# A change to a kernel

A Trainium2 kernel in raw Bass. Each change is traced through the code before it is run; then its result is given, and at the end why.

## The inputs

From the reference program:

~~~python
kernel_name = 'mk_perceiver_d1_seqx_r2_0d6eca'
~~~

The reference program's inputs, by name, type and shape:

~~~text
x: float32 [1, 256, 512]
ctx_1024: float32 [1, 25088, 512]
L0_xattn_Wq: float32 [512, 512]
L0_xattn_bq: float32 [512]
L0_xattn_Wk: float32 [512, 512]
L0_xattn_bk: float32 [512]
L0_xattn_Wv: float32 [512, 512]
L0_xattn_bv: float32 [512]
L0_attn_w_in: float32 [1536, 512]
L0_attn_kernel_offsets: float32 [16, 16]
L0_attn_kernel_amplitudes: float32 [16, 16]
L0_attn_kernel_sharpness: float32 [16, 16]
L0_ffn_Wg: float32 [512, 8]
L0_ffn_W1: float32 [8, 512, 1024]
L0_ffn_W2: float32 [8, 512, 1024]
L0_ffn_W3: float32 [8, 1024, 512]
~~~

## The kernel

This version passes the check below. Parts that the changes do not touch are left out, as marked.

~~~python
import math
from contextlib import ExitStack
import concourse.bass as bass
from concourse import mybir
ALU = mybir.AluOpType
ACT = mybir.ActivationFunctionType
F16 = mybir.dt.float16
F32 = mybir.dt.float32
I32 = mybir.dt.int32
AX = mybir.AxisListType.X
P = 128
D = 512
DT = D // P
T = 256
S = 25088
CH = 512
NCH = S // CH
HC = CH // 2
NB = 8
DK = 64
# ... lines 21 to 23 left out
Q, K, V = range(3)
# ... lines 25 to 28 left out
NG = NB // 2
PV_LAG = 2
UNITS = 7
QUARTER = 256
EPS = 1e-5
H2 = 16
HD = D // H2
# ... lines 36 to 38 left out
PIECE = 256
# ... lines 40 to 42 left out
LAST = NCH - 1
HH_SCALE = 64.0
NR = E - 1
# ... lines 46 to 52 left out
def exists(c, n, count=NCH):
    return not isinstance(c, int) or 0 <= c + n < count
def after(c, n, least=0):
    return not isinstance(c, int) or c + n >= least
def back(c, u, lag, per=NG):
    return (c, u - lag) if u >= lag else (c - 1, u - lag + per)
# ... lines 59 to 91 left out
def layer(nc, x, ctxt, wq, wk, wv, bv, cols, w_in_dram, wg, w1, w2, w3, out):
    with ExitStack() as ctx:
        def sb(name, shape, dt, stack=ctx):
            return stack.enter_context(nc.sbuf_tensor(name, shape, dt))
# ... lines 96 to 99 left out
        tisa_dram = nc.dram_tensor("tisa_scores", (H2, 2, T), F32, kind="Internal")
# ... lines 101 to 114 left out
        o_acc = sb("o_acc", [P, 2, 2, 4, DK], F32)
        l_acc = sb("l_acc", [P, 2 * NB], F32)
        nmax = [sb(f"nmax{i}", [P, 2 * NB], F32) for i in range(2)]
        lsum = [sb(f"lsum{i}", [P, 2 * NB], F32) for i in range(2)]
        dmax = sb("dmax", [P, 2 * NB], F32)
        alpha = sb("alpha", [P, 2 * NB], F32)
        cmax = sb("cmax", [P, 2, 4], F32)
        nabs = sb("nabs", [P, 2], F32)
        tsel = sb("tsel", [P, 2, H2], F32)
        cross = ExitStack()
        ctx_f = [sb(f"ctx_f{i}", [P, DT, CH], F32, cross) for i in range(2)]
        t_f = sb("t_f", [P, 4, 2, QUARTER], F32, cross)
        ctx_s = [[sb(f"ctx_s{i}{k}", [P, 7, 2, QUARTER], F16, cross) for k in range(2)] for i in range(2)]
# ... lines 128 to 133 stand in the diff
        setup = ExitStack()
        w_f = [sb(f"w_f{i}", [P, DT, D], F32, setup) for i in range(3)]
        sum_f = [sb(f"sum_f{i}", [P, 4, 2, QUARTER], F32, setup) for i in range(2)]
        q_f = sb("q_f", [P, DT, T], F32, setup)
        setup.close()
        prob = sb("prob", [P, 2, 4 * HC], F32, cross)
        p_s = sb("p_s", [P, 2, 2, 4 * HC], F16, cross)
        pt_s = sb("pt_s", [P, NG, 2, 8, P], F16, cross)
        tisa_e = sb("tisa_e", [P, 2, 2 * T], F32, cross)
        rel = sb("rel", [P, 2 * T], F32, cross)
        reli = sb("reli", [P, 2 * T], I32, cross)
        cross.close()
        w_in = ExitStack()
        w_in_f = [sb(f"w_in_f{i}", [P, DT, D], F32, w_in) for i in range(3)]
        w_in_s = [None, None, None]
        w_in_s[V] = [sb(f"w_in_s{V}{k}", [P, DT, D], F16, w_in) for k in range(2)]
# ... lines 150 to 154 left out
        for i in (Q, K):
            w_in_s[i] = [sb(f"w_in_s{i}{k}", [P, DT, D], F16, itself) for k in range(2)]
        tisa = sb("tisa", [P, H2, 3, P], F32, itself)
# ... lines 158 to 173 left out
        which = sb("which", [P, NR], F32)
# ... lines 175 to 216 left out
        ps_proj, ps_s, ps_o = psum("ps_proj", 4), psum("ps_s", 2), psum("ps_o", 2)
        turned_p = [sem(f"turned_p{g}") for g in range(NG)]
# ... lines 219 to 232 left out
        tisa_summed, tisa_out = sem("tisa_summed"), sem("tisa_out")
# ... lines 234 to 239 left out
        unit_done, seeded, m5_done, u4_done, c22_done = sem("unit_done"), sem("seeded"), sem("m5_done"), sem("u4_done"), sem("c22_done")
        block_high, block_low = sem("block_high"), sem("block_low")
        s_done, cmax_done, nmax_done, exp_done = sem("s_done"), sem("cmax_done"), sem("nmax_done"), sem("exp_done")
        p_high, p_low, pv_done = sem("p_high"), sem("p_low"), sem("pv_done")
        dmax_done, alpha_done, scaled, added = sem("dmax_done"), sem("alpha_done"), sem("scaled"), sem("added")
# ... lines 245 to 255 left out
        xt_done, picked, weight_split = sem("xt_done"), sem("picked"), sem("weight_split")
        gathered, gat_high, gat_low = sem("gathered"), sem("gat_high"), sem("gat_low")
        y_high, scattered, stream_step = sem("y_high"), sem("scattered"), sem("stream_step")
        hg_done, silu_done, hh_done, hh_high, hh_low = sem("hg_done"), sem("silu_done"), sem("hh_done"), sem("hh_high"), sem("hh_low")
# ... lines 260 to 272 stand in the diff
            return k_s[1][0][:, 2 * m + kk, :].rearrange("p (t k) -> p t k", t=2)
        PLAIN = ((0, 3), (1, 2))
        def out_k(kk, odd, i, j):
# ... lines 276 to 282 stand in the diff
        def cross_steps(eng, step):
            for c in (-1, 0, 1):
                step(c, c % 2)
            with eng.Fori(2, LOOP_END - 1, 2) as r:
# ... lines 287 to 304 left out
        def _(sp):
            def load_chunk(k, odd):
                src = ctxt[k] if isinstance(k, int) else ctxt[bass.ds(k, 1)].rearrange("a p t c -> p (a t) c")
# ... lines 308 to 318 left out
            def turn_p(c, g):
                if after(c, -1):
                    sp.wait_ge(pv_done, NG * (c - 1) + g + 1)
                    sp.sem_inc(may_turn, 1)
                for k, split in enumerate((p_high, p_low)):
                    sp.wait_ge(split, NG * c + g + 1)
                    sp.sem_inc(may_turn, 1)
                    sp.dma_start_transpose(pt_s[:, g, k, :, :], p_s[:, g % 2, k, :]).then_inc(turned_p[g], 16)
            def step(c, odd):
                for g in range(NG):
# ... lines 329 to 338 left out
                    if isinstance(c, int) and (c, g) == (LAST, 1):
                        sp.wait_ge(tisa_out, 1)
                        sp.dma_start(tisa_dram.ap().rearrange("h o m -> h (o m)"),
                                     reli[0:H2, :].bitcast(F32)).then_inc(tisa_stored, 16)
# ... lines 343 to 350 left out
            sp.wait_ge(added, 2 * NCH)
# ... lines 352 to 384 left out
        def _(pool):
            pool.memset(ident[:, :], 0.0).then_inc(pool_step, 1)
            pool.memset(tsel[:, :, :], 1.0).then_inc(pool_step, 1)
# ... lines 388 to 390 left out
            pool.affine_select(out=tsel[:, :, :], in_=tsel[:, :, :], compare_op=ALU.is_ge, fill=0.0, base=0,
                               pattern=[[P, 2], [-K2, H2]], channel_multiplier=1).then_inc(pool_step, 1)
            pool.wait_ge(pool_step, 3)
            pool.affine_select(out=tsel[:, :, :], in_=tsel[:, :, :], compare_op=ALU.is_ge, fill=0.0, base=K2 - 1,
                               pattern=[[-P, 2], [K2, H2]], channel_multiplier=-1).then_inc(sel_ready, 1)
# ... lines 396 to 427 left out
            def weight_sums(m):
# ... lines 429 to 436 left out
                pool.tensor_tensor(out=s1, in0=a21, in1=a22, op=ALU.add).then_inc(s_sum[m], 1)
# ... lines 438 to 442 left out
            def rescale(c, half, odd):
# ... lines 444 to 446 left out
                if after(c, -1):
                    pool.wait_ge(added, n - 1)
                else:
                    pool.wait_ge(state_ready, 1)
                acc = o_acc[:, half, :, :, :].rearrange("p r u d -> p (r u) d")
# ... lines 452 to 456 left out
                pool.tensor_tensor(out=l_acc[:, cols], in0=l_acc[:, cols], in1=lsum[odd][:, cols],
                                   op=ALU.add).then_inc(scaled, 1)
            def step_max(c, half, odd):
                cols = slice(NB * half, NB * half + NB)
                n = 2 * c + half
                pool.wait_ge(nmax_done, NG * c + 2 * half + 2)
# ... lines 463 to 520 left out
        def _(act):
# ... lines 522 to 526 left out
            def ctx_highs(k, odd, half):
                if half == 0:
                    act.wait_ge(ctx_loaded[odd], 8 * k + (16 - 8 * odd))
                    act.activation(ctx_s[odd][0][:, 0:2, :, :].rearrange("p b t k -> p (b t) k"), ctx_f[odd][:, :, 0:QUARTER],
# ... lines 531 to 536 stand in the diff
            def weight_high(m, half):
                w, high = w_f[1 + m], (wk_s, wv_s)[m][0]
                if m:
                    act.wait_ge(wv_loaded, 16)
                else:
                    act.wait_ge(wk_loaded[half], 16)
                if half == 0:
                    act.activation(high[:, 0, :, :], w[:, 0:2, 0:QUARTER], ACT.Copy, scale=W_SCALE).then_inc(w_high, 1)
                    act.activation(a21_s(m, 0), w[:, 0:2, QUARTER:D], ACT.Copy, scale=W_SCALE).then_inc(w_high, 1)
                else:
                    for t in range(2):
                        ins = act.activation(high[:, 1:3, t, :], w[:, 2 + t, :].rearrange("p (i d) -> p i d", i=2), ACT.Copy,
                                             scale=W_SCALE)
                    ins.then_inc(w_high, 1)
            def first_high(half):
                act.wait_ge(ctx_loaded[0] if half else first_loaded, 16)
                for j in range(2):
                    ins = act.activation(ctx_s[0][0][:, PLAIN[half][j], :, :],
                                         ctx_f[0][:, 2 * half:2 * half + 2, j * QUARTER:(j + 1) * QUARTER], ACT.Copy)
                ins.then_inc(ctx_high, 1)
            def plain_highs(h, g):
                act.wait_ge(unit_done, 4 * h + g + 1)
                if h == 0:
                    ins = act.activation(k_s[0][0][:, g, :], ps_proj[:, g, :], ACT.Identity, bias=bk_s[:, g:g + 1])
                else:
                    ins = act.activation(v_s[0][0][:, g, :], ps_proj[:, g, :], ACT.Copy)
                ins.then_inc(block_high, 1)
            def weight_sum_highs(m):
                high = (wk_s, wv_s)[m][0]
                for n in range(2):
                    act.wait_ge(s_sum[m], 3 + n)
                    act.activation(high[:, 3 + 2 * n:5 + 2 * n, :, :], sum_f[m][:, 2 * n:2 * n + 2, :, :], ACT.Copy,
                                   scale=W_SCALE).then_inc(w_high, 1)
            def seed(k, h):
                g = 2 * k + h
                act.wait_ge(unit_done, units_through(g) + 1)
                act.wait_ge(block_low, 4 * g - 1)
                a, b = half_bank(bank(h, 0)), half_bank(bank(h, 1))
                if h == 0:
                    for t in range(2):
                        ins = act.activation(b[:, t, :], a[:, t, :], ACT.Identity, bias=bk_s[:, 2 + t:3 + t])
                else:
                    ins = act.activation(b, a, ACT.Copy)
                ins.then_inc(seeded, 1)
            def copy_m5(k, h):
                g = 2 * k + h
# ... lines 583 to 592 stand in the diff
                    act.wait_ge(unit_done, units_through(g) + {C11: 4, C12: 6, C21: 7}[which])
                if h == 1:
                    ins = act.activation(out_v(0, odd, i, j), ps, ACT.Copy)
                elif which == C11:
                    for t in range(2):
                        ins = act.activation(out_k(0, odd, i, j)[:, t, :], ps[:, t, :], ACT.Identity, bias=bk_s[:, t:t + 1])
                else:
                    ins = act.activation(out_k(0, odd, i, j), ps, ACT.Copy)
                ins.then_inc(block_high, 1)
            def alphas(c, half):
                n = 2 * c + half
                cols = slice(NB * half, NB * half + NB)
                act.wait_ge(dmax_done, n + 1)
                if after(c, -1):
                    act.wait_ge(scaled, n - 1)
                act.activation(alpha[:, cols], dmax[:, cols], ACT.Exp).then_inc(alpha_done, 1)
            def exps(c, g, odd):
                act.wait_ge(nmax_done, NG * c + g + 1)
                if g % 2 == 0 and after(c, -2):
                    act.wait_ge(scaled, 2 * (c - 2) + g // 2 + 1)
                for b in range(2):
# ... lines 614 to 620 stand in the diff
                act.wait_ge(exp_done, NG * c + g + 1)
                fc, fg = back(c, g, 2)
                if exists(fc, 0):
                    act.wait_ge(turned_p[fg], 32 * fc + 32)
                act.activation(p_s[:, g % 2, 0, :], prob[:, g % 2, :], ACT.Copy, scale=P_SCALE).then_inc(p_high, 1)
            def w_in_highs(i, half):
                act.wait_ge(w_in_loaded[i], 16)
                act.activation(w_in_s[i][0][:, 2 * half:2 * half + 2, :], w_in_f[i][:, 2 * half:2 * half + 2, :], ACT.Copy,
                               scale=FW_SCALE).then_inc(w_in_high[i], 1)
            def step(c, odd):
                for h in range(2):
                    strassen = exists(c, 1) and after(c, 0)
                    if exists(c, h) and after(c, h - 1):
                        block_highs(c + h, 1 - h, C21, odd if h == 0 else 1 - odd)
                    if not after(c, 0):
# ... lines 636 to 662 stand in the diff
                    if isinstance(c, int) and c == NCH - 2:
                        if h == 0:
                            act.wait_ge(ctx_low, UNITS * NCH)
                            act.dma_start(w_in_f[V][:, :, :], w_in_dram[V]).then_inc(w_in_loaded[V], 16)
                            act.wait_ge(unit_done, units_through(2 * LAST))
                        w_in_highs(K, h)
                    if isinstance(c, int) and c == LOOP_END + 1:
                        act.wait_ge(tisa_arg, h + 1)
                        act.activation(tisa_e[:, h, :], tisa_e[:, h, :], ACT.Exp).then_inc(tisa_exp, 1)
# ... lines 672 to 684 left out
            def x_highs(i):
                for r in range(2):
                    act.wait_ge(ln_turned, 2 * i + r + 1)
                    act.activation(x_s[0][:, :, r * P:(r + 1) * P], ps_s[:, r, :].rearrange("p (t c) -> p t c", t=DT),
                                   ACT.Copy).then_inc(x_high, 1)
            def kq_highs(e):
                act.wait_ge(kq_done, e + 1)
                act.activation(kq_s[0][:, e, :, :].rearrange("p i c -> p (i c)"), KQ_BANK[e], ACT.Copy,
                               scale=A_SCALE / FW_SCALE).then_inc(kq_high, 1)
            def v2_highs(r):
                act.wait_ge(v2_done, r + 1)
                act.activation(v2_s[0][:, r * D:(r + 1) * D], ps_o[:, r, :], ACT.Copy, scale=A_SCALE / FW_SCALE).then_inc(v2_high, 1)
            def exps2(p):
# ... lines 698 to 702 left out
                act.activation(nmax2[:, 1, p % 2, :], nmax2[:, 0, p % 2, :], ACT.Identity, bias=shift[:, :]).then_inc(nmax2_done, 1)
# ... lines 704 to 706 left out
                for j in range(2):
                    for r in range(2):
                        slot = 2 * (p % 2) + j
                        ins = act.activation(prob2[:, slot, r * T:(r + 1) * T], logit[:, slot, r * T:(r + 1) * T], ACT.Exp,
                                             bias=nmax2[:, 1, p % 2, 2 * j + r:2 * j + r + 1])
                ins.then_inc(exp2_done, 1)
            def p2_highs(p):
# ... lines 714 to 716 left out
                act.activation(p2_s[:, p % 2, 0, :], prob2[:, 2 * (p % 2):2 * (p % 2) + 2, :].rearrange("p h c -> p (h c)"),
                               ACT.Copy).then_inc(p2_high, 1)
            def piece_highs(j, n):
# ... lines 720 to 726 left out
                act.activation(weights(0, j)[:, n, :], wst[:, j % 4, n, :], ACT.Copy, scale=FW_SCALE).then_inc(piece_high, 1)
# ... lines 728 to 743 left out
            act.activation(wg_s[0][:, :, :], wg_sb[:, :, :], ACT.Copy, scale=FW_SCALE).then_inc(wg_high, 1)
# ... lines 745 to 749 left out
            act.activation(gone[:, 5, :], gone[:, 4, :], ACT.Exp, scale=1.0 / FW_SCALE).then_inc(gate_exp, 1)
            def take_gathered(k):
# ... lines 752 to 755 left out
                act.activation(place[:, k, :], ps_s[:, 0, 0:T], ACT.Copy).then_inc(gat_high, 1)
# ... lines 757 to 764 left out
            for n in range(NSTEP):
# ... lines 766 to 774 left out
                act.activation(lanes(hh_s[0][:, n % 4, :], n), lanes(hh[:, n % 2, :], n), ACT.Copy).then_inc(hh_high, 1)
# ... lines 776 to 784 left out
        def _(dve):
# ... lines 786 to 794 left out
            def normalised(src):
# ... lines 796 to 798 left out
                dve.tensor_scalar(rstd[:, :], mv[:, :, 1], EPS, None, ALU.add).then_inc(var_ready, 1)
# ... lines 800 to 809 left out
            def turned(i):
                for r in range(2):
                    dve.wait_ge(ln_turned, 2 * i + r + 1)
                    dve.tensor_copy(xnT[:, :, r * P:(r + 1) * P],
                                    ps_s[:, r, :].rearrange("p (t c) -> p t c", t=DT)).then_inc(xT_ready, 1)
# ... lines 815 to 847 left out
            def plain_lows(h, g):
# ... lines 849 to 852 left out
                else:
                    ins = dve.tensor_tensor(v_s[0][1][:, g, :], ps_proj[:, g, :], v_s[0][0][:, g, :], ALU.subtract)
                ins.then_inc(block_low, 1)
# ... lines 856 to 866 left out
            def tisa_args(g):
                if g == 0:
                    dve.wait_ge(rel_ready, 1)
                    dve.scalar_tensor_tensor(out=nabs[:, :], in0=shrp_sb, scalar=-1.0, in1=shrp_sb, op0=ALU.mult, op1=ALU.min)
                    link(dve.tensor_copy(rel[:, :], reli[:, :]))
                d = tisa_e[:, g, :]
# ... lines 873 to 875 left out
                if g == 1:
                    dve.wait_ge(sel_ready, 1)
                    for i in range(2):
                        ins = dve.tensor_scalar(tsel[:, i, :], tsel[:, i, :], amp_sb[:, i:i + 1], None, ALU.mult)
                    ins.then_inc(sel_ready, 1)
            def bias_rows():
                for r in range(2):
                    ins = dve.tensor_tensor(xb[:, r, :], stream[:, r, :], bvb[:, :], ALU.add)
# ... lines 884 to 890 stand in the diff
                    ins = dve.tensor_scalar(q_f[:, t, :], ps_o[:, t // 2, (t % 2) * T:(t % 2 + 1) * T], bq_sb[:, t:t + 1],
                                            Q_SCALE, ALU.add, ALU.mult)
                link(ins)
                link(dve.tensor_copy(q_s[0][:, :, :], q_f[:, :, :]))
                ins = dve.tensor_tensor(q_s[1][:, :, :], q_f[:, :, :], q_s[0][:, :, :], ALU.subtract)
                ins.then_inc(q_ready, 1)
            def by_group(t, g):
# ... lines 898 to 905 stand in the diff
                    dve.wait_ge(dmax_done, 2 * c - 1)
                if g == 2 and after(c, -1):
                    dve.wait_ge(dmax_done, 2 * c)
                dve.scalar_tensor_tensor(out=by_group(nmax[odd], g), in0=cmax[:, g % 2, :].rearrange("p (b r) -> p r b", b=2),
                                         scalar=-LOGIT_SCALE, in1=by_group(nmax[1 - odd], g), op0=ALU.mult, op1=ALU.min).then_inc(nmax_done, 1)
            def p_lows(c, g):
                dve.wait_ge(p_high, NG * c + g + 1)
                dve.scalar_tensor_tensor(out=p_s[:, g % 2, 1, :], in0=prob[:, g % 2, :], scalar=P_SCALE, in1=p_s[:, g % 2, 0, :],
# ... lines 914 to 920 stand in the diff
                elif which == C11:
                    for t in range(2):
                        ins = dve.scalar_tensor_tensor(out=out_k(1, odd, i, j)[:, t, :], in0=ps[:, t, :], scalar=bk_s[:, t:t + 1],
                                                       in1=out_k(0, odd, i, j)[:, t, :], op0=ALU.add, op1=ALU.subtract)
                else:
                    ins = dve.tensor_tensor(out_k(1, odd, i, j), ps, out_k(0, odd, i, j), ALU.subtract)
                ins.then_inc(block_low, 1)
            def add_u4(k, h):
                g, b, c_ = 2 * k + h, half_bank(bank(h, 1)), half_bank(bank(h, 2))
                dve.wait_ge(unit_done, units_through(g) + 3)
                dve.wait_ge(m5_done, g - 1)
                if h == 0:
                    for t in range(2):
                        ins = dve.scalar_tensor_tensor(out=c_[:, t, :], in0=b[:, t, :], scalar=bk_d[:, t:t + 1], in1=m5_f[:, t, :],
                                                       op0=ALU.add, op1=ALU.add)
                else:
                    ins = dve.tensor_tensor(c_, b, m5_f[:, :, :], ALU.add)
                ins.then_inc(u4_done, 1)
# ... lines 939 to 951 stand in the diff
                cols = slice(NB * half, NB * half + NB)
                dve.wait_ge(scaled, 2 * LAST + half + 1)
                dve.wait_ge(added, 2 * LAST - 1 + half)
                link(dve.reciprocal(l_acc[:, cols], l_acc[:, cols]))
                acc3 = o_acc[:, half, :, :, :].rearrange("p r u d -> p (r u) d")
                link(dve.tensor_tensor(acc3, acc3, l_acc[:, cols].unsqueeze(2).to_broadcast([P, NB, DK]), ALU.mult))
                link(dve.scalar_tensor_tensor(out=by_rows(stream, half), in0=o_acc[:, half, :, :, :]
                                         .rearrange("p r u d -> p r (u d)"), scalar=1.0 / (P_SCALE * W_SCALE),
                                         in1=by_rows(xb, half), op0=ALU.mult, op1=ALU.add))
            def last_o(half):
# ... lines 962 to 968 stand in the diff
                                              .rearrange("p r u d -> p r (u d)"), scalar=1.0 / (P_SCALE * W_SCALE),
                                              in1=by_rows(stream, half), op0=ALU.mult, op1=ALU.add))
                return stats(stream, half)
            def w_in_lows(i, half):
                dve.wait_ge(w_in_high[i], half + 1)
                rows = slice(2 * half, 2 * half + 2)
                dve.scalar_tensor_tensor(out=w_in_s[i][1][:, rows, :], in0=w_in_f[i][:, rows, :], scalar=FW_SCALE,
                                         in1=w_in_s[i][0][:, rows, :], op0=ALU.mult, op1=ALU.subtract).then_inc(w_in_low[i], 1)
            def step(c, odd):
                for h in range(2):
                    strassen = exists(c, 1) and after(c, 0)
                    if exists(c, h) and after(c, h - 1):
                        block_lows(c + h, 1 - h, C21, odd if h == 0 else 1 - odd)
                    if not after(c, 0):
                        for g in range(NG):
                            plain_lows(h, g)
                        if h == 0:
# ... lines 986 to 1007 stand in the diff
                    if isinstance(c, int) and c == LOOP_END + 1:
                        tisa_args(h)
                    if isinstance(c, int) and c == NCH - 2:
# ... lines 1011 to 1024 stand in the diff
                p_lows(LAST, 2)
                p_lows(LAST, 3)
                last_o(0)
# ... lines 1028 to 1031 left out
            cross_steps(dve, lambda c, odd: step(c, odd) if not isinstance(c, int) or c < LAST else last_step() if c == LAST else None)
            normalised(stream)
            def x_lows(i):
                for r in range(2):
                    dve.wait_ge(x_high, 2 * i + r - 1)
                    dve.tensor_tensor(x_s[1][:, :, r * P:(r + 1) * P], ps_s[:, r, :].rearrange("p (t c) -> p t c", t=DT),
# ... lines 1038 to 1043 left out
            def v2_lows(r):
                dve.wait_ge(v2_high, r + 1)
                dve.scalar_tensor_tensor(out=v2_s[1][:, r * D:(r + 1) * D], in0=ps_o[:, r, :], scalar=A_SCALE / FW_SCALE,
                                         in1=v2_s[0][:, r * D:(r + 1) * D], op0=ALU.mult, op1=ALU.subtract).then_inc(v2_low, 1)
            def logits(p):
# ... lines 1049 to 1054 left out
                for j in range(2):
                    h, slot = 2 * p + j, 2 * (p % 2) + j
                    bias = bass.AP(tisa, h * 3 * P + 2 * P - 1, [[H2 * 3 * P, P], [P, 2], [-1, 2 * P]])
# ... lines 1058 to 1107 left out
            def route():
# ... lines 1109 to 1122 left out
                dve.tensor_tensor(chosen[:, :, :], first, second, ALU.add).then_inc(chosen_ready, 1)
            def over_ranks(v):
                return v.unsqueeze(1).to_broadcast([P, NR, E])
            def experts_by_rank():
# ... lines 1127 to 1138 left out
                dve.tensor_copy(whichi[:, :], which[:, :]).then_inc(which_ready, 1)
# ... lines 1140 to 1162 left out
            def weigh():
                dve.wait_ge(gate_exp, 1)
                link(dve.tensor_scalar(den, ex, 1.0, None, ALU.add))
                link(dve.reciprocal(den, den))
                link(dve.tensor_scalar(wt1, den, 1.0 / (FW_SCALE * HH_SCALE), None, ALU.mult))
                link(dve.tensor_tensor(ex, ex, wt1, ALU.mult))
                link(dve.tensor_tensor(first, first, spread(wt1), ALU.mult))
                link(dve.tensor_tensor(second, second, spread(ex), ALU.mult))
                link(dve.tensor_tensor(comb[:, :].rearrange("p (r e) -> p r e", r=2), first, second, ALU.add))
            def take_gathered(k):
# ... lines 1173 to 1176 left out
                dve.tensor_scalar(wslot[:, k:k + 1], ps_s[:, 1, 0:1], Y_SCALE / WT_SCALE, None, ALU.mult).then_inc(gat_low, 1)
            def take_y(q):
                for i in range(row_tiles(q)):
# ... lines 1180 to 1183 left out
                    bank = y_out(q, i)
# ... lines 1185 to 1200 left out
            def take_scattered():
                dve.wait_ge(scattered, len(RTILES))
                for r in range(2):
                    dve.wait_ge(stream_step, taken[0] - 1)
                    taken[0] += 1
                    dve.scalar_tensor_tensor(out=stream[:, r, :], in0=ps_s[:, r, :], scalar=1.0 / Y_SCALE, in1=stream[:, r, :],
                                             op0=ALU.mult, op1=ALU.add).then_inc(stream_step, 1)
# ... lines 1208 to 1211 left out
            for n in range(NSTEP + 2):
# ... lines 1213 to 1237 left out
                if n == 3:
                    weigh()
# ... lines 1240 to 1247 left out
        def _(pe):
            THREE = ((0, 0), (1, 0), (0, 1))
            def turn(i):
                for r in range(2):
                    pe.wait_ge(ln_done, 2 * i + r + 1)
                    for t in range(DT):
                        ins = pe.transpose(ps_s[:, r, t * P:(t + 1) * P], xn[:, r, t * P:(t + 1) * P], ident[:, :])
                    ins.then_inc(ln_turned, 1)
            pe.wait_ge(ident_ready, 1)
            def tisa_scores():
# ... lines 1258 to 1264 stand in the diff
                pe.wait_ge(xT_ready, 2)
                for e in range(DT):
                    for t in range(DT):
                        ins = pe.matmul(ps_o[:, e // 2, (e % 2) * T:(e % 2 + 1) * T], w_f[0][:, t, e * P:(e + 1) * P],
                                        xnT[:, t, :], start=(t == 0), stop=(t == DT - 1))
                ins.then_inc(q_done, 1)
            def unit(k, odd, h, m):
                w, x, role = m
                n = (M1, M5, M6, M2, M7, M3, M4).index(m)
                g, fresh = 2 * k + h, m in (M1, M5)
                if isinstance(k, int) and k == 1 and m in (M5, M7):
                    pe.wait_ge(w_split, 7 + 2 * h + (M5, M7).index(m))
                if h == 0:
                    pe.wait_ge(ctx_low, UNITS * k + n + 1)
# ... lines 1279 to 1285 stand in the diff
                    pe.wait_ge(u4_done, g - 1)
                elif m == M4:
                    pe.wait_ge(c22_done, g - 1)
                for sub in range(2):
                    for t in range(2):
                        for i, (a, b) in enumerate(THREE):
# ... lines 1292 to 1295 left out
                            ins = pe.matmul(ps_proj[:, bank(h, role), sub * QUARTER:(sub + 1) * QUARTER], lhsT, rhs,
# ... lines 1297 to 1299 left out
            def plain(h, g):
                half, sub = g // 2, g % 2
                if h == 1:
                    pe.wait_ge(w_split, 6)
                    pe.wait_ge(block_low, g + 1)
                for n in range(2):
                    for t in range(DT):
# ... lines 1307 to 1312 left out
                        for i, (a, b) in enumerate(THREE):
# ... lines 1314 to 1320 left out
                            else:
                                lhsT, rhs = x[:, sub * P:(sub + 1) * P], w
                            ins = pe.matmul(ps_proj[:, g, n * QUARTER:(n + 1) * QUARTER], lhsT, rhs,
                                            start=(n == 0 and t == 0 and i == 0), stop=(n == 1 and t == DT - 1 and i == 2),
# ... lines 1325 to 1353 stand in the diff
                        col = r * QUARTER + (u % 4) * DK
# ... lines 1355 to 1361 stand in the diff
            def step(c, odd):
                for h in range(2):
                    if not after(c, 0):
                        for g in range(NG):
                            if h == 0 and g == 2:
                                turn(0)
                            plain(h, g)
                        if h == 0:
                            project_q()
                    def units(*which):
# ... lines 1372 to 1394 stand in the diff
                    weigh(LAST, g, odd)
# ... lines 1396 to 1402 stand in the diff
            keep_busy(5)
            pe.wait_ge(x_split, 2)
            def project_kq(e, parts=(K, Q)):
                if e == 0:
                    pe.wait_ge(w_in_low[K], 2)
                    pe.wait_ge(w_in_low[Q], 2)
                for n, i in enumerate((K, Q)):
                    if i in parts:
                        for t in range(DT):
                            for k, (a, b) in enumerate(THREE):
                                ins = pe.matmul(KQ_BANK[e][:, n * T:(n + 1) * T], w_in_s[i][a][:, t, e * P:(e + 1) * P],
# ... lines 1414 to 1416 left out
            def project_v2(r):
                pe.wait_ge(kq_low, r + 1)
                pe.wait_ge(w_in_low[V], 2)
                for t in range(DT):
                    for k, (a, b) in enumerate(THREE):
                        ins = pe.matmul(ps_o[:, r, :], x_s[a][:, t, r * P:(r + 1) * P], w_in_s[V][b][:, t, :],
                                        start=(t == 0 and k == 0), stop=(t == DT - 1 and k == 2))
                ins.then_inc(v2_done, 1)
            def scores2(e):
# ... lines 1426 to 1428 left out
                for r in range(2):
                    for n, (a, b) in enumerate(THREE):
                        for j in range(4):
                            rows = slice(HD * j, HD * j + HD)
                            ins = pe.matmul(ps_proj[:, j, r * T:(r + 1) * T], kq_s[a][rows, e, 1, r * P:(r + 1) * P],
                                            kq_s[b][rows, e, 0, :], start=(n == 0), stop=(n == 2))
                ins.then_inc(s2_done, 1)
            def weigh2(p):
# ... lines 1437 to 1442 left out
                for j in range(2):
                    g = 2 * p + j
                    for r in range(2):
                        col = 8 * r + g % 8
# ... lines 1447 to 1450 left out
                        for s in range(2):
                            for n, (a, b) in enumerate(THREE):
                                col = r * QUARTER + (g % 8) * HD
# ... lines 1454 to 1513 left out
            def hidden(n):
# ... lines 1515 to 1524 left out
                for m in range(2):
                    for i, u in enumerate(units_of(n)):
                        for t in range(DT):
                            for k, (a, b) in enumerate(THREE):
                                col = t * PIECE + (u % 2) * P
# ... lines 1530 to 1533 left out
            def weigh3(n):
# ... lines 1535 to 1539 left out
                units = units_of(n)
                for r in range(row_tiles(q)):
                    for i, u in enumerate(units):
                        for k, (a, b) in enumerate(THREE):
                            col = (r + i) * P
# ... lines 1545 to 1604 left out
~~~

## The check

Each version is built for the chip and then run in the instruction-level simulator with its race detector on. The run must end, and the outputs must be finite and agree with the reference within bounds. A version can fail by a data race, a semaphore race, a deadlock, NaN or inf, wrong values, a read of memory that it has not written, or a refusal by the build. The simulator fills memory that was never written with NaN and refuses most reads of bytes that still belong to an earlier tile.

## Change 1, to the kernel above

~~~diff
--- before.py
+++ after.py
@@ -128,6 +128,7 @@
         wk_s = [sb(f"wk_s{k}", [P, 7, 2, QUARTER], F16, cross) for k in range(2)]
         wv_s = [sb(f"wv_s{k}", [P, 7, 2, QUARTER], F16, cross) for k in range(2)]
         m5_f = sb("m5_f", [P, 2, QUARTER], F32, cross)
+        c22_f = sb("c22_f", [P, 2, QUARTER], F32, cross)
         q_s = [sb(f"q_s{k}", [P, NG, T], F16, cross) for k in range(2)]
         k_s = [[sb(f"k_s{i}{k}", [P, NG, CH], F16, cross) for k in range(2)] for i in range(2)]
         v_s = [[sb(f"v_s{i}{k}", [P, 4, D], F16, cross) for k in range(2)] for i in range(2)]
@@ -260,13 +261,17 @@
         y_done, first_half, combined = sem("y_done"), sem("first_half"), sem("combined")
         LOOP_END = NCH - 5
         CROSS_PV = NG * NCH
-        def score_bank(c, g, head):
-            return ps_proj[:, head, :] if isinstance(c, int) and c == LAST and g % 2 else ps_s[:, head, :]
+        def score_banks(c, g):
+            if isinstance(c, int) and c == LAST and g >= 2:
+                return (ps_proj[:, 0:2, :], ps_s[:, :, :])[g - 2]
+            return (ps_s[:, :, :], ps_o[:, :, :])[g % 2]
+        def out_bank(c, half):
+            return ps_o[:, 0, :] if isinstance(c, int) and c == LAST and half else ps_proj[:, 3, :]
         KQ_BANK = (ps_o[:, 0, :], ps_o[:, 1, :], ps_s[:, 0, :], ps_s[:, 1, :])
         PAIRS = H2 // 2
-        M1, M5, M6, M2, M7, M3, M4 = (0, 0, 0), (3, 3, 3), (4, 4, 1), (1, 1, 0), (5, 5, 1), (6, 2, 2), (2, 6, 1)
+        M1, M5, M6, M2, M7, M3, M4 = (0, 0, 0), (3, 3, 2), (4, 4, 1), (1, 1, 0), (5, 5, 1), (6, 2, 2), (2, 6, 1)
         def bank(h, role):
-            return (0, (1, 2)[h], (2, 1)[h], 3)[role]
+            return (0, (1, 2)[h], (2, 1)[h])[role]
         def units_through(g):
             return UNITS * g - 6
         def a21_s(m, kk):
@@ -276,7 +281,7 @@
             return k_s[odd][kk][:, 2 * i:2 * i + 2, j * HC:(j + 1) * HC]
         def out_v(kk, odd, i, j):
             return v_s[odd][kk][:, 2 * j:2 * j + 2, i * QUARTER:(i + 1) * QUARTER]
-        C11, C22, C12, C21 = (0, 0, 0), (3, 1, 1), (2, 0, 1), (1, 1, 0)
+        C11, C22, C12, C21 = (0, 0, 0), (None, 1, 1), (2, 0, 1), (1, 1, 0)
         def half_bank(n):
             return ps_proj[:, n, :].rearrange("p (t k) -> p t k", t=2)
         block = ctx.enter_context(nc.Block())
@@ -531,6 +536,7 @@
                                    ACT.Copy).then_inc(ctx_high, 1)
                 else:
                     act.activation(ctx_s[odd][0][:, 2, :, :], ctx_f[odd][:, 2:4, QUARTER:CH], ACT.Copy).then_inc(ctx_high, 1)
+            def sum_highs(k, odd, half):
                 act.wait_ge(t_sum, 4 * k - 1 + half)
                 act.activation(ctx_s[odd][0][:, 3 + 2 * half:5 + 2 * half, :, :], t_f[:, 2 * half:2 * half + 2, :, :],
                                ACT.Copy).then_inc(t_high, 1)
@@ -583,10 +589,10 @@
                 act.wait_ge(unit_done, units_through(g) + 2)
                 if not isinstance(k, int) or g >= 3:
                     act.wait_ge(c22_done, g - 2)
-                act.activation(m5_f[:, :, :], half_bank(bank(h, 3)), ACT.Copy).then_inc(m5_done, 1)
+                act.activation(m5_f[:, :, :], half_bank(bank(h, 2)), ACT.Copy).then_inc(m5_done, 1)
             def block_highs(k, h, which, odd):
                 role, i, j = which
-                g, ps = 2 * k + h, half_bank(bank(h, role))
+                g, ps = 2 * k + h, c22_f[:, :, :] if which == C22 else half_bank(bank(h, role))
                 if which == C22:
                     act.wait_ge(c22_done, g - 1)
                 else:
@@ -614,7 +620,7 @@
                     for r in range(2):
                         col = NB * (g // 2) + 4 * r + 2 * (g % 2) + b
                         ins = act.activation(prob[:, g % 2, (2 * b + r) * HC:(2 * b + r + 1) * HC],
-                                             score_bank(c, g, b)[:, r * HC:(r + 1) * HC], ACT.Exp, bias=nmax[odd][:, col:col + 1],
+                                             score_banks(c, g)[:, b, r * HC:(r + 1) * HC], ACT.Exp, bias=nmax[odd][:, col:col + 1],
                                              scale=LOGIT_SCALE, accum_out=lsum[odd][:, col:col + 1])
                 ins.then_inc(exp_done, 1)
             def p_highs(c, g):
@@ -636,27 +642,27 @@
                         for g in range(NG):
                             plain_highs(h, g)
                         weight_sum_highs(h)
-                    if strassen:
-                        seed(c + 1, h)
-                    pc, pg = back(c, 2 * h, 1)
-                    if exists(pc, 0):
-                        p_highs(pc, pg)
                     if exists(c, -1) and h == 0:
                         alphas(c - 1, 1)
                     if exists(c, 0) and h == 1:
                         alphas(c, 0)
                     if strassen:
+                        seed(c + 1, h)
+                    if exists(c, 2):
+                        ctx_highs(c + 2, odd, h)
+                    if strassen:
                         copy_m5(c + 1, h)
                     if exists(c, 0):
                         exps(c, 2 * h, odd)
+                        p_highs(c, 2 * h)
+                    if exists(c, 2):
+                        sum_highs(c + 2, odd, h)
                     if exists(c, 0):
-                        p_highs(c, 2 * h)
+                        exps(c, 2 * h + 1, odd)
                     if strassen:
                         block_highs(c + 1, h, C11, 1 - odd)
-                    if exists(c, 2):
-                        ctx_highs(c + 2, odd, h)
                     if exists(c, 0):
-                        exps(c, 2 * h + 1, odd)
+                        p_highs(c, 2 * h + 1)
                     if strassen:
                         for which in (C22, C12):
                             block_highs(c + 1, h, which, 1 - odd)
@@ -884,7 +890,7 @@
                 ins.then_inc(state_ready, 1)
             def tisa_scores():
                 dve.wait_ge(tisa_summed, 1)
-                dve.tensor_copy(reli[0:H2, :].bitcast(F32), ps_proj[0:H2, 3, :]).then_inc(tisa_out, 1)
+                dve.tensor_copy(reli[0:H2, :].bitcast(F32), ps_proj[0:H2, 2, :]).then_inc(tisa_out, 1)
             def split_q():
                 dve.wait_ge(q_done, 1)
                 for t in range(DT):
@@ -898,8 +904,7 @@
                 return t[:, NB * (g // 2):NB * (g // 2) + NB].rearrange("p (r u) -> p r u", r=2)[:, :, 2 * (g % 2):2 * (g % 2) + 2]
             def maxima(c, g, odd):
                 dve.wait_ge(s_done, NG * c + g + 1)
-                ps = ps_proj[:, 0:2, :] if isinstance(c, int) and c == LAST and g % 2 else ps_s[:, :, :]
-                dve.tensor_reduce(cmax[:, g % 2, :], ps.rearrange("p b (r k) -> p (b r) k", r=2), AX,
+                dve.tensor_reduce(cmax[:, g % 2, :], score_banks(c, g).rearrange("p b (r k) -> p (b r) k", r=2), AX,
                                   ALU.max).then_inc(cmax_done, 1)
                 dve.wait_ge(cmax_done, NG * c + g + 1)
                 if g == 0 and after(c, -1):
@@ -914,7 +919,7 @@
                                          op0=ALU.mult, op1=ALU.subtract).then_inc(p_low, 1)
             def block_lows(k, h, which, odd):
                 role, i, j = which
-                g, ps = 2 * k + h, half_bank(bank(h, role))
+                g, ps = 2 * k + h, c22_f[:, :, :] if which == C22 else half_bank(bank(h, role))
                 dve.wait_ge(block_high, 4 * g + 1 + (C11, C22, C12, C21).index(which))
                 if h == 1:
                     ins = dve.tensor_tensor(out_v(1, odd, i, j), ps, out_v(0, odd, i, j), ALU.subtract)
@@ -939,13 +944,13 @@
             def add_c22(k, h):
                 g = 2 * k + h
                 dve.wait_ge(unit_done, units_through(g) + 5)
-                dve.tensor_tensor(half_bank(bank(h, 3)), half_bank(bank(h, 1)), m5_f[:, :, :], ALU.add).then_inc(c22_done, 1)
+                dve.tensor_tensor(c22_f[:, :, :], half_bank(bank(h, 1)), m5_f[:, :, :], ALU.add).then_inc(c22_done, 1)
             def add_o(c, half):
                 n = 2 * c + half
                 dve.wait_ge(pv_done, NG * c + 2 * half + 2)
                 dve.wait_ge(scaled, n + 1)
                 acc = o_acc[:, half, :, :, :].rearrange("p u r d -> p (u r d)")
-                dve.tensor_tensor(acc, acc, ps_o[:, half, :], ALU.add).then_inc(added, 1)
+                dve.tensor_tensor(acc, acc, out_bank(c, half), ALU.add).then_inc(added, 1)
             def by_rows(t, half):
                 return t[:, :, half * QUARTER:(half + 1) * QUARTER]
             def last_base(half):
@@ -962,7 +967,7 @@
                 cols = slice(NB * half, NB * half + NB)
                 dve.wait_ge(pv_done, NG * LAST + 2 * half + 2)
                 acc3 = o_acc[:, half, :, :, :].rearrange("p r u d -> p (r u) d")
-                dve.tensor_tensor(acc3, ps_o[:, half, :].rearrange("p (u d) -> p u d", u=NB),
+                dve.tensor_tensor(acc3, out_bank(LAST, half).rearrange("p (u d) -> p u d", u=NB),
                                   l_acc[:, cols].unsqueeze(2).to_broadcast([P, NB, DK]), ALU.mult).then_inc(added, 1)
                 dve.wait_ge(added, 2 * LAST + half + 1)
                 link(dve.scalar_tensor_tensor(out=by_rows(stream, half), in0=o_acc[:, half, :, :, :]
@@ -986,22 +991,20 @@
                             split_q()
                             bias_rows()
                         weight_sum_lows(h)
-                    if exists(c, 0):
-                        maxima(c, 2 * h, odd)
-                    pc, pg = back(c, 2 * h, 1)
-                    if exists(pc, 0):
-                        p_lows(pc, pg)
-                    if strassen:
-                        add_u4(c + 1, h)
                     if exists(c, -1):
                         add_o(c - 1, h)
                     if exists(c, 0):
+                        maxima(c, 2 * h, odd)
                         maxima(c, 2 * h + 1, odd)
+                    if strassen:
+                        add_u4(c + 1, h)
+                    if exists(c, 0):
+                        p_lows(c, 2 * h)
                     if strassen:
                         add_c22(c + 1, h)
                         block_lows(c + 1, h, C11, 1 - odd)
                     if exists(c, 0):
-                        p_lows(c, 2 * h)
+                        p_lows(c, 2 * h + 1)
                     if strassen:
                         for which in (C22, C12):
                             block_lows(c + 1, h, which, 1 - odd)
@@ -1011,14 +1014,13 @@
                         w_in_lows(K, h)
             def last_step():
                 block_lows(LAST, 1, C21, LAST % 2)
+                add_o(LAST - 1, 0)
                 maxima(LAST, 0, LAST % 2)
-                p_lows(LAST - 1, 3)
                 maxima(LAST, 1, LAST % 2)
-                add_o(LAST - 1, 0)
                 tisa_scores()
                 p_lows(LAST, 0)
+                maxima(LAST, 2, LAST % 2)
                 add_o(LAST - 1, 1)
-                maxima(LAST, 2, LAST % 2)
                 p_lows(LAST, 1)
                 maxima(LAST, 3, LAST % 2)
                 last_base(0)
@@ -1258,7 +1260,7 @@
                 pe.wait_ge(sel_ready, 2)
                 pe.wait_ge(tisa_exp, 2)
                 for g in range(2):
-                    ins = pe.matmul(ps_proj[0:H2, 3, :], tsel[:, g, :], tisa_e[:, g, :], start=(g == 0), stop=(g == 1))
+                    ins = pe.matmul(ps_proj[0:H2, 2, :], tsel[:, g, :], tisa_e[:, g, :], start=(g == 0), stop=(g == 1))
                 ins.then_inc(tisa_summed, 1)
             def project_q():
                 pe.wait_ge(wq_loaded, 16)
@@ -1279,7 +1281,7 @@
                 if m == M1:
                     pe.wait_ge(block_low, 4 * g - 3)
                 elif m == M5:
-                    pe.wait_ge(block_low, 4 * g - 2 + (2 if isinstance(k, int) and g == 2 else 0))
+                    pe.wait_ge(block_low, 4 * g)
                 elif m == M6:
                     pe.wait_ge(seeded, g - 1)
                 elif m == M7:
@@ -1325,29 +1327,32 @@
                                             skip_group_check=True)
                 ins.then_inc(unit_done, 1)
             def scores(c, g, odd):
+                last = isinstance(c, int) and c == LAST
                 if g == 0:
-                    pe.wait_ge(block_low, 8 * c + 4)
+                    pe.wait_ge(block_low, 8 if isinstance(c, int) and c == 0 else 8 * c + 4)
                 if isinstance(c, int) and c == 0 and g == 0:
                     pe.wait_ge(q_ready, 1)
-                if isinstance(c, int) and c == LAST and g == 1:
-                    pe.wait_ge(block_low, 8 * LAST + 7)
-                elif isinstance(c, int) and c == LAST and g >= 2:
-                    pe.wait_ge(exp_done, NG * c + g - 1)
-                elif g >= 1 or after(c, -1):
+                if last and g == 2:
+                    pe.wait_ge(block_low, 8 * LAST + 8)
+                elif last and g == 3:
+                    pe.wait_ge(exp_done, NG * LAST + 1)
+                elif g % 2 == 0 and (g or after(c, -1)):
                     pe.wait_ge(exp_done, NG * c + g)
                 for r in range(2):
                     for n, (a, b) in enumerate(THREE):
                         for head in range(2):
                             rows = slice(DK * head, DK * head + DK)
-                            ins = pe.matmul(score_bank(c, g, head)[:, r * HC:(r + 1) * HC], q_s[a][rows, g, r * P:(r + 1) * P],
+                            ins = pe.matmul(score_banks(c, g)[:, head, r * HC:(r + 1) * HC], q_s[a][rows, g, r * P:(r + 1) * P],
                                             k_s[odd][b][rows, g, r * HC:(r + 1) * HC], start=(n == 0), stop=(n == 2))
                 ins.then_inc(s_done, 1)
             def weigh(vc, vg, vodd):
                 pe.wait_ge(turned_p[vg], 32 * vc + 32)
                 if vg == 0:
                     pe.wait_ge(block_low, 8 * vc + 8)
-                if vg % 2 == 0 and after(vc, -1):
-                    pe.wait_ge(added, 2 * vc + vg // 2 - 1)
+                if isinstance(vc, int) and vc == LAST and vg == 2:
+                    pe.wait_ge(exp_done, NG * LAST + 2)
+                elif vg % 2 == 0 and (vg or after(vc, -1)):
+                    pe.wait_ge(added, 2 * vc + vg // 2)
                 for head in range(2):
                     u = 2 * vg + head
                     for r in range(2):
@@ -1355,7 +1360,7 @@
                         for i in range(2):
                             tile = 2 * r + i
                             for n, (a, b) in enumerate(THREE):
-                                ins = pe.matmul(ps_o[:, vg // 2, col:col + DK], pt_s[:, vg, a, 4 * head + tile, :],
+                                ins = pe.matmul(out_bank(vc, vg // 2)[:, col:col + DK], pt_s[:, vg, a, 4 * head + tile, :],
                                                 v_s[vodd][b][:, tile, u * DK:(u + 1) * DK],
                                                 start=(i == 0 and n == 0), stop=(i == 1 and n == 2))
                 ins.then_inc(pv_done, 1)
@@ -1372,23 +1377,26 @@
                         for m in which:
                             if exists(c, 1) and after(c, 0):
                                 unit(c + 1, 1 - odd, h, m)
-                    for half, before, between, behind in ((0, (M1,), (M5, M6), (M2,)), (1, (), (M7, M3), (M4,))):
-                        g = 2 * h + half
-                        units(*before)
-                        if exists(c, 0):
-                            scores(c, g, odd)
-                        units(*between)
-                        vc, vg = back(c, g, PV_LAG)
+                    def weighted(half):
+                        vc, vg = back(c, 2 * h + half, PV_LAG)
                         if exists(vc, 0):
-                            weigh(vc, vg, odd if g >= PV_LAG else 1 - odd)
-                        units(*behind)
+                            weigh(vc, vg, odd if 2 * h + half >= PV_LAG else 1 - odd)
+                    units(M1)
+                    if exists(c, 0):
+                        scores(c, 2 * h, odd)
+                        scores(c, 2 * h + 1, odd)
+                    units(M5, M6)
+                    weighted(0)
+                    units(M2)
+                    weighted(1)
+                    units(M7, M3, M4)
             def last_step():
                 odd = LAST % 2
                 scores(LAST, 0, odd)
                 scores(LAST, 1, odd)
+                scores(LAST, 2, odd)
                 tisa_scores()
                 weigh(LAST - 1, 2, 1 - odd)
-                scores(LAST, 2, odd)
                 weigh(LAST - 1, 3, 1 - odd)
                 scores(LAST, 3, odd)
                 for g in range(NG):
@@ -1396,7 +1404,7 @@
             cross_steps(pe, lambda c, odd: step(c, odd) if not isinstance(c, int) or c < LAST else last_step() if c == LAST else None)
             def keep_busy(count):
                 for _ in range(count):
-                    pe.matmul(ps_proj[:, 2, :], w_in_s[K][0][:, 0, 0:P], w_in_s[K][0][:, 1, :], start=True, stop=True)
+                    pe.matmul(ps_proj[:, 0, :], w_in_s[K][0][:, 0, 0:P], w_in_s[K][0][:, 1, :], start=True, stop=True)
             pe.wait_ge(w_in_low[K], 2)
             keep_busy(8)
             turn(1)
~~~

### Trace

1. The hunks, in order.
- `c22_f` is added: [P,2,256] F32, 2048 bytes per partition, in `cross`.
- `score_banks` puts even g in `ps_s` and odd g in `ps_o`; LAST g=2 goes to `ps_proj` 0:2 and g=3 to `ps_s`. `out_bank` is `ps_proj` 3, or `ps_o` 0 for (LAST, half 1).
- M5 takes role 2, and role 3 disappears. C22 takes role None and is read from `c22_f`.
- `sum_highs` is split from `ctx_highs`; `copy_m5` reads role 2; `exps` uses `score_banks`.
- The ACT and DVE step orders change, and the lagged `p_highs`/`p_lows` become unlagged.
- tisa moves from bank 3 to bank 2. `add_c22`, `add_o` and `last_o` get new operands.
- Waits change in M5, `scores` and `weigh`. PE order changes, and `keep_busy` uses bank 0.

2. Does anything read bank role None? `ps = c22_f[:, :, :] if which == C22 else half_bank(...)` is a lazy conditional in both block functions, so `bank(h, None)` is never evaluated. `c22_f` and `out_k`/`out_v` are both [P,2,256].

3. Strassen banks. Roles map to (0,1,2) for h=0 and (0,2,1) for h=1. Does M5 destroy live data in its role 2 bank? That bank was role 1 of group g-1, last read by C21. M5 waits `block_low` 4*g, which is all four lows of group g-1. For g=2 the value is 8, all plain lows, and bank 2 was plain (1,2). For g=3 the value is 12. C21 of g-1 heads the same half on ACT and DVE and needs only M4 of the previous half, so no cycle forms.

4. `seed` writes role 1, which was role 2 of g-1, last read by C12. It waits `block_low` 4g-1 = 4(g-1)+3, exactly C12. At g=2 it waits 7, past plain (1,1).

5. Accumulation. M6 must add onto the seed, and M3 onto `add_u4`'s output. The Trainium skill's PSUM page says engine writes leave the written bits alone. Role 1 of g had bits set by M5 and M3 of g-1 in the same bank (plain for g=2). Role 2 of g has them set by M5 itself. `copy_m5` waits for unit 2, and `add_u4` waits `m5_done` g-1 before overwriting bank role 2. The add therefore sees the saved M5, and M3 finds set bits. The M5 start line is left out; the `fresh` test still names M5.

6. `c22_f` reuse. `add_c22(g)` overwrites the block read by ACT C22(g-1). DVE's own `block_lows` C22(g-1) waits `block_high` 4(g-1)+2 first, so ACT has read it. First write precedes first read: ACT waits `c22_done` g-1, and DVE's low waits on that high. M4 still waits `c22_done`, which means bank role 1 has been read. Operands: one PSUM and one SBUF input, SBUF output, legal on VectorE.

7. Score banks. `scores(c,0)` waits `exp_done` 4c, so all four exps of c-1 are out of `ps_s` and `ps_o`; `scores(c,1)` inherits that. `scores(c,2)` waits 4c+2, freeing both; g=3 inherits. At c=0, `q_ready` shows that `split_q` finished with `ps_o`, and `block_low` 8 that plain banks are done. Maxima reads finish before `nmax_done`, which exps awaits, so DVE and ACT do not share a bank at once.

8. LAST (48). `scores(48,2)` writes banks 0 and 1 after `block_low` 392, all 98 groups × 4. tisa follows it into bank 2, whose last reader (C21 of group 97) is within that 392. `scores(48,3)` reuses `ps_s` after `exp_done` 193, exps (48,0). `weigh(48,2)` uses `ps_o` 0 after 194, exps (48,1). `keep_busy` in bank 0 follows `weigh(48,2)`, which needed the turned prob of (48,2), hence its exps and maxima.

9. Output bank 3 now serves both halves. `weigh(vc,0)` waits `added` 2vc, which is add_o(vc-1,1). `weigh(vc,2)` waits 2vc+1, which is add_o(vc,0). For vc=0 the first wait is skipped, but `block_low` 8 covers plain bank 3. `add_o` waits `pv_done` for both groups of its half.

10. `prob[g%2]`: exps(g) must follow p_lows(g-2), and of the waits in `exps` only `nmax_done` can show it. DVE now issues maxima 2h, maxima 2h+1, then p_lows 2h, 2h+1. Hence p_lows(2h-2) and p_lows(2h-1) both precede maxima(2h). In the last step the order is maxima 0,1, p_lows 0, maxima 2, p_lows 1, maxima 3: p_lows 0 before maxima 2, p_lows 1 before maxima 3. The Trainium skill gives VectorE a strict FIFO, and each p_low still waits its `p_high`. `p_s` stays guarded by `turned_p` 32*fc+32.

11. Was a lagged instance lost or doubled? p_highs(LAST,3) formerly fell to a c=NCH step; it now runs in step LAST. p_lows(LAST-1,3) left `last_step` because step LAST-1 now does it. `last_step` keeps p_lows 0 to 3. The counts agree.

12. `ctx_highs` moved earlier: does it overwrite `ctx_s` still read by chunk c's units? For c≥1, block_highs C21 at the start of ACT's half awaits all seven units of chunk c. For c=0, seed(1,0) precedes it and awaits `unit_done` 9, past the eight plain units.

13. Cycles. DVE now runs add_o(c-1,h) before maxima(c,2h). add_o(c-1,0) needs weigh(c-1,1), issued in PE step c-1; add_o(c-1,1) needs weigh(c-1,3), in PE step c h=0. Both precede the maxima's scores of that half. It also needs `scaled` from Pool. If Pool put that rescale behind a low waiting for the `t_high` of add_o's own half, a ring through exps would close; Pool's step lines are left out. ACT's `alphas(c-1,1)` at h=0 and `alphas(c,0)` at h=1 supply rescale's input a half before add_o needs it. `ctx_highs` before exps likewise depends on the left-out load order on SP.
copy_m5 before exps needs only M5, behind scores that wait on earlier exps. add_c22 behind p_lows(c,2h) needs p_highs, which follow copy_m5 but no M4. weigh(c,0) needs add_o(c-1,1), early in that DVE half. No printed ring.

14. Space: growth is 2048 bytes and the total cannot be formed. `w_in_f` lies from the start of `cross` (24576 bytes, `ctx_f` plus `t_f`), below the insertion at 83968, so that overlay is unmoved.

15. Every moved bank has a matching wait on the printed lines. The riskiest new access is weigh into the single bank 3, closed by `pe.wait_ge(added, 2 * vc + vg // 2)`. What remains is a possible ring through left-out Pool or SP order. The forecast is a pass.

Verdict before the run: it passes the check (chance of passing: 82 in 100).

### Result

The version passed the check. It also gave the right result on a Trainium2 chip.

## Why change 1 passed

A near version failed with a data race:

~~~text
RaceCondition: Single-core race (core 0)
WRITE(prob) without proper synchronization with prior op READ(prob) which is DVE instruction #1410, but this WRITE is only synchronized with DVE instructions through #1409.
Prior Instruction I-3564 : DVE TensorScalarPtr wait:S[p_high]>=193 out=[dt.float16@p_s_set+1024:[[4096, 128], [1, 1024]]] in=[dt.float32@prob_set:[[2048, 128], [1, 1024]], 4096, dt.float16@p_s_set:[[4096, 128], [1, 1024]]] op0=AluOpType.mult reverse0=False op1=AluOpType.subtract reverse1=False apply_transpose=False is_tensor_scalar_addr=False is_scalar_tensor_tensor=True is_tensor_tensor_scan=False negate_second_output=False  update:S[p_low]++1
[cut]
~~~

From that version to this one:

~~~diff
--- before.py
+++ after.py
@@ -1019,6 +1019,6 @@
                 maxima(LAST, 1, LAST % 2)
                 tisa_scores()
+                p_lows(LAST, 0)
                 maxima(LAST, 2, LAST % 2)
-                p_lows(LAST, 0)
                 add_o(LAST - 1, 1)
                 p_lows(LAST, 1)
~~~

The place that the near version breaks is the reuse of the two halves of `prob`. `exps(c, g, odd)` writes `prob[:, g % 2, ...]`, and `p_lows(c, g - 2)` must have read that half first. Of the waits in `exps`, only `act.wait_ge(nmax_done, NG * c + g + 1)` can show it. The last instruction of each `maxima` call raises `nmax_done` on the DVE queue, so among DVE instructions it vouches only for itself and those issued before it. That rule comes from the code and the message; the Trainium skill's strict FIFO for VectorE agrees.

In `last_step` the passing order is `p_lows(LAST, 0)`, then `maxima(LAST, 2, LAST % 2)`. For g=2 the wait value is 4·48+3 = 195.

The near version swaps those two lines. Its message names the prior read: DVE #1410, waiting `p_high` >= 193 = 4·48+0+1, reading `prob` at offset 0. That is `p_lows(LAST, 0)`. The write is ordered only through #1409, the instruction just before, likely the `nmax_done` update of `maxima(LAST, 2)`. The writer is not named; it is likely an `exps(LAST, 2)` activation. The near version on a chip: not run.

Elsewhere, `step` issues `p_lows(c, 2h)` and `p_lows(c, 2h + 1)` before the next half's `maxima`, which keeps the same order.

The trace in hindsight. The forecast was right. Step 10 decided it: it named `nmax_done` as the only cover in `exps` and checked "p_lows 0 before maxima 2", the very order that the near version breaks.

Step 12 is false in "all seven units of chunk c": a chunk has fourteen units, and `units_through(2c+1) + 7` = 14c+8 covers the eight plain units and all fourteen of each chunk through c. The conclusion stands.

Step 13 is false in "copy_m5 before exps needs only M5": it also waits `c22_done` at g-2 from g=3 on, which is `add_c22` of the previous group, so no ring follows.

Steps 5, 11 and 13 rested partly on left-out lines: the M5 start flag, the ACT step range, and the Pool and SP order. The pass settles the open doubts about a ring and about space.

To carry over. When a change reorders one engine's queue, check for each reused buffer whether the semaphore that its next writer waits on is raised after the buffer's last read in that queue, including in the separately written last step.
